# A change to a kernel

A Trainium2 kernel in raw Bass. Each change is traced through the code before it is run; then its result is given, and at the end why.

## The inputs

From the reference program:

~~~python
kernel_name = 'mk_decoder_preln_d1_seqx_r8_8abb14'
~~~

The reference program's inputs, by name, type and shape:

~~~text
x: float32 [64, 64, 128]
ctx_1024: float32 [64, 64, 128]
L0_attn_Wq: float32 [128, 128]
L0_attn_Wk: float32 [128, 32]
L0_attn_Wv: float32 [128, 32]
L0_attn_Wo: float32 [128, 128]
L0_xattn_Wq: float32 [16, 128, 64]
L0_xattn_Wk: float32 [16, 128, 64]
L0_xattn_Wv: float32 [16, 128, 64]
L0_xattn_Wo: float32 [1024, 128]
L0_ffn_Wg: float32 [128, 8]
L0_ffn_bg: float32 [8]
L0_ffn_W1: float32 [8, 128, 512]
L0_ffn_b1: float32 [8, 512]
L0_ffn_W2: float32 [8, 512, 128]
L0_ffn_b2: float32 [8, 128]
~~~

## The kernel

This version passes the check below. Parts that the changes do not touch are left out, as marked.

~~~python
import concourse.bass as bass
from concourse import mybir
from contextlib import ExitStack
FP32 = mybir.dt.float32
FP32R = mybir.dt.float32r
BF16 = mybir.dt.bfloat16
ALU = mybir.AluOpType
ACT = mybir.ActivationFunctionType
AX = mybir.AxisListType
P = 128
BATCH, SEQ, D = 64, 64, 128
STEP = 4
TOK = STEP * SEQ
TPS = TOK // P
STEPS = BATCH // STEP
TILES = BATCH * SEQ // P
# ... lines 17 to 19 left out
HALF = H2 // 2
VW = HD2 + 1
H1, G1, HD1 = 16, 4, 8
HG = H1 // G1
MAX_ROW, ALIBI_ROW = 96, 100
E, HID = 8, 512
CH = HID // P
TOPK = 2
ROWS = 2 * P
REGION = BATCH * SEQ + ROWS
RUNS = (TOPK * BATCH * SEQ + E * (ROWS - 1)) // ROWS
FULL = BATCH * SEQ // ROWS
META = D
WIDTH = D + 2
def live(i, n):
    return not isinstance(i, int) or 0 <= i < n
def wait(eng, sem, value):
    if not isinstance(value, int) or value > 0:
        eng.wait_ge(sem, value)
def cap(count, n):
    return min(count, n) if isinstance(count, int) else count
def pipeline(eng, first, last, body, ahead=2, behind=2, steps=STEPS, unroll=2):
    lo = -(-behind // unroll) * unroll
    hi = (steps - ahead) // unroll * unroll
    for s in range(first, lo):
        body(s, s % unroll)
    with eng.Fori(lo // unroll, hi // unroll) as turn:
        for n in range(unroll):
            body(unroll * turn + n, n)
    for s in range(hi, last):
        body(s, s % unroll)
class Later:
    def __init__(self, keep):
# ... lines 53 to 65 left out
        self.rows = f32r("ca_rows", 2, HALF * SEQ)
# ... lines 67 to 77 left out
def self_attention(nc, x_sb, x_dram, x_loaded, later, w, sem, sb, pb):
# ... lines 79 to 81 left out
    wq_hi, wq_lo = f32r("sa_wq_hi", HG, P), f32r("sa_wq_lo", HG, P)
    wk_hi, wk_lo = f32r("sa_wk_hi", G1, P), f32r("sa_wk_lo", G1, P)
    wv, wo = f32("sa_wv", P), f32("sa_wo", P)
    ident, ones_gd = later.ident, f32("sa_ones", 2, 32)
    q_rows, k_rows = f32("sa_q_rows", STEP * HG * SEQ), f32("sa_k_rows", STEP * G1 * SEQ)
    half, eps = f32("sa_half", TPS), f32("sa_eps", TPS)
    zeros = f32("sa_zeros", STEP * HG * SEQ)
# ... lines 89 to 91 left out
    xT, xT_hi, xT_lo = f32("sa_xT", 2, TOK), f32r("sa_xT_hi", 2, TOK), f32r("sa_xT_lo", 2, TOK)
    q_st = f32r("sa_q_st", 2, STEP, HG, SEQ)
    k_st = f32r("sa_k_st", 2, STEP, G1, SEQ)
    v_bd = f32("sa_v_bd", 2, STEP, 96)
    z = f32("sa_z", 2, 2, P)
    probs = f32("sa_probs", 2, 2, HG * SEQ)
    recip, att = f32("sa_recip", HG * SEQ), f32("sa_att", 2, HG, SEQ)
    attT = f32("sa_attT", 2, TOK)
    ps_t = pb("ps_t")
    ps_proj = [pb("ps_proj0"), pb("ps_proj1")]
    ps_s, ps_z, ps_st = pb("ps_s"), pb("ps_z"), pb("ps_st")
# ... lines 103 to 108 left out
    s_T, s_V, s_proj = sem("sa_transposed"), sem("sa_v_product"), sem("sa_qk_product")
    s_xTf, s_xThi, s_xTlo = sem("sa_xT_copied"), sem("sa_xT_hi_done"), sem("sa_xT_lo_done")
    s_vbd = sem("sa_v_placed")
    s_hi, s_lo = sem("sa_qk_hi_done"), sem("sa_qk_lo_done")
    s_S, s_max, s_Z, s_rows = sem("sa_scores"), sem("sa_max"), sem("sa_max_transposed"), sem("sa_max_rows")
    s_ST, s_exp, s_PV = sem("sa_scoresT"), sem("sa_exp_done"), sem("sa_pv_product")
# ... lines 115 to 119 left out
    for n in ("even", "odd"):
        scratch = nc.dram_tensor(f"sa_scratch_{n}", (HG, 32, STEP, SEQ), FP32).ap()
        by_batch.append(scratch.rearrange("h r b q -> r h b q"))
        by_head.append(scratch.rearrange("h r b q -> (h r) (b q)"))
    s_Wo, s_res, s_reset = sem("sa_out_product"), sem("sa_residual"), sem("sa_max_rows_reset")
    wqT, wkT, wv_raw = f32("ca_wqT", H2 // 2, P), f32("ca_wkT", H2 // 2, P), f32("ca_wv_raw", H2 * HD2)
    pick_raw, tri_raw = f32("ca_pick_raw", P), f32("ro_tri_raw", P)
    a_raw = f32("ca_a_raw", 4 * P)
    s_later, s_cleared, s_conv = sem("later_loaded"), sem("later_cleared"), sem("later_converted")
    s_aprod, s_ascaled, s_asplit = sem("ca_a_product"), sem("ca_a_scaled"), sem("ca_a_split")
    s_split = sem("sa_qk_weights_split")
    s_qk, s_rest = sem("sa_qk_weights_loaded"), sem("sa_constant_rows")
    LOADS, LATER = 7, 17
    with nc.Block() as block:
        @block.sync
        def _(sp):
            for dst, src in ((wq_raw[:, :], w["sa_wq"]), (wk_raw[:, :], w["sa_wk"])):
                sp.dma_start(dst, src).then_inc(s_qk, 16)
            for dst, src in ((ident[:, :], w["ident"]), (z[:, :, :, :], w["sa_z"]),
                             (q_rows[MAX_ROW:P, :], w["sa_q_rows"][MAX_ROW:P, :]),
                             (k_rows[MAX_ROW:P, :], w["sa_k_rows"][MAX_ROW:P, :]), (wv[:, :], w["sa_wv"]),
                             (ones_gd[:, :, :], w["sa_ones"]), (wo[:, :], w["sa_wo"])):
                sp.dma_start(dst, src).then_inc(s_wload, 16)
            rest = slice(TPS * X_PARTS[-1], TILES)
            sp.dma_start(x_sb[:, rest, :], x_dram[:, rest, :]).then_inc(x_loaded[-1], 16)
            for dst, src in ((wqT[:, :, :], w["ca_wqT"]), (wkT[:, :, :], w["ca_wkT"]), (wv_raw[:, :], w["ca_wv"]),
                             (later.mask[:, :], w["ca_mask"]), (later.own[0:8, :, :], w["ca_own"]),
                             (pick_raw[:, :], w["ca_pick"]),
                             (later.wo[:, :, :], w["ca_wo"]), (later.wg[:, :], w["ff_wg"]),
                             (later.bg[:, :, :], w["ff_bg"]), (later.index[:, :], w["ff_index"]),
                             (later.dest[:, :, :], w["ff_dest"]), (later.starts[:, :], w["ff_starts"]),
                             (tri_raw[:, :], w["ff_tri"]), (later.thresholds[:, :, :], w["ff_thresholds"]),
                             (later.upto[:, :, :], w["ff_upto"]), (later.run_no[:, :], w["ff_run_no"]),
                             (later.pad[:, :, :], w["ff_pad"])):
                sp.dma_start(dst, src).then_inc(s_later, 16)
            def body(s, par):
                if live(s - 1, STEPS):
                    wait(sp, s_att, s)
                    for b in range(STEP):
                        sp.dma_start(by_batch[1 - par][:, :, b, :], att[32 * b:32 * b + 32, 1 - par, :, :])\
                          .then_inc(s_out[1 - par], 16)
                    wait(sp, s_out[1 - par], STEP * moved(s - 1, 1 - par))
                    sp.dma_start(attT[:, 1 - par, :], by_head[1 - par]).then_inc(s_move[1 - par], 16)
            pipeline(sp, 1, STEPS + 1, body)
        @block.gpsimd
        def _(pool):
            nc.gpsimd.memset(half[:, :], -0.5).then_inc(s_zero, 1)
            nc.gpsimd.memset(v_bd[:, :, :, :], 0.0).then_inc(s_zero, 1)
            nc.gpsimd.memset(eps[:, :], EPS).then_inc(s_zero, 1)
            nc.gpsimd.memset(zeros[:, :], 0.0).then_inc(s_zero, 1)
            pool.wait_ge(s_zero, 4)
            pool.wait_ge(s_wload, 16 * LOADS)
            for st, rows in ((q_st, q_rows), (k_st, k_rows)):
                nc.gpsimd.tensor_tensor(st[MAX_ROW:P, 1, :, :, :].rearrange("p b h q -> p (b h q)"), rows[MAX_ROW:P, :],
                                        zeros[MAX_ROW:P, :], ALU.add).then_inc(s_rest, 1)
            pool.wait_ge(s_rest, 2)
            def body(s, par):
                if live(s + 2, STEPS):
                    wait(pool, s_aggr, s + 3)
                    wait(pool, s_rstd, s + 2)
                    wait(pool, s_reset, s - 1)
                    nc.gpsimd.tensor_tensor(var_eps[:, :], mean_var[:, par, :, 1], eps[:, :], ALU.add).then_inc(s_vare, 1)
                    pool.wait_ge(s_vare, s + 3)
                    nc.gpsimd.tensor_tensor(rstd[:, par, :], var_eps[:, :], half[:, :], ALU.pow).then_inc(s_rstd, 1)
                if live(s - 1, STEPS) and live(s + 1, STEPS):
                    wait(pool, s_ST, STEP * s)
                    if live(s + 2, STEPS):
                        wait(pool, s_rstd, s + 3)
                    wait(pool, s_reset, s - 1)
                    nothing = zeros[MAX_ROW:ALIBI_ROW, :]
                    nc.gpsimd.tensor_tensor(q_st[MAX_ROW:ALIBI_ROW, 1 - par, :, :, :].rearrange("p b h q -> p (b h q)"),
                                            nothing, nothing, ALU.add).then_inc(s_reset, 1)
            pipeline(pool, -2, STEPS, body)
            pool.wait_ge(s_reset, STEPS - 2)
            nc.gpsimd.memset(later.v_bd[:, :, :, :, :, :], 0.0).then_inc(s_cleared, 1)
            nc.gpsimd.memset(later.rows[0:64, :, :].bitcast(FP32), 0.0).then_inc(s_cleared, 1)
            pool.wait_ge(s_cleared, 2)
            for b in range(2):
                nc.gpsimd.memset(later.v_bd[64 * b:64 * b + 64, :, :, :, b, HD2:VW], 1.0).then_inc(s_cleared, 1)
        @block.scalar
        def _(act):
            act.wait_ge(s_wload, 16 * LOADS)
# ... lines 202 to 214 stand in the diff
                        act.wait_ge(s_zero, 4)
                    for g2 in range(2):
                        src = ps_t[64 * g2:64 * g2 + 64, :].rearrange("p (b r) -> p b r", b=STEP)[:, :, 0:32]
                        src = src.rearrange("p b (g c) -> p b g c", g=2)[:, :, :, HD1 * g2:HD1 * g2 + HD1]
                        dst = v_bd[64 * g2:64 * g2 + 64, 1 - par, :, :].rearrange("p b (g c) -> p b g c", g=2)
                        nc.scalar.copy(dst[:, :, :, HD1 * g2:HD1 * g2 + HD1], src).then_inc(s_vbd, 1)
                if b == 2 and live(s + 2, STEPS):
# ... lines 222 to 237 stand in the diff
            pipeline(act, -2, STEPS + 1, body)
            act.wait_ge(s_later, 16 * LATER)
            nc.scalar.copy(later.wv_hi[:, :], wv_raw[:, :]).then_inc(s_conv, 1)
            for c in range(4):
                act.wait_ge(s_aprod, c + 1)
                wait(act, s_asplit, 2 * c)
                nc.scalar.mul(a_raw[:, :], ps_proj[c % 2][:, :], HD2 ** -0.5).then_inc(s_ascaled, 1)
            for dst, src in ((later.pick, pick_raw), (later.tri, tri_raw)):
                nc.scalar.copy(dst[:, :], src[:, :]).then_inc(s_conv, 1)
            for buf in range(2):
                nc.scalar.copy(later.rows[64:P, buf, :], later.mask[64:P, :]).then_inc(s_conv, 1)
        @block.vector
        def _(dve):
            dve.wait_ge(s_qk, 32)
            flat = lambda t: t[:, :, :].rearrange("p a n -> p (a n)")
            for n, (raw, hi, lo, scale) in enumerate(((wq_raw, wq_hi, wq_lo, HD1 ** -0.5), (wk_raw, wk_hi, wk_lo, 1.0))):
                nc.vector.tensor_scalar(raw[:, :], raw[:, :], scale, None, ALU.mult).then_inc(s_split, 1)
                dve.wait_ge(s_split, 3 * n + 1)
                nc.vector.tensor_copy(flat(hi), raw[:, :]).then_inc(s_split, 1)
                dve.wait_ge(s_split, 3 * n + 2)
                nc.vector.tensor_tensor(flat(lo), raw[:, :], flat(hi).bitcast(FP32), ALU.subtract).then_inc(s_split, 1)
            dve.wait_ge(s_wload, 16 * LOADS)
            def fold_weights():
                dve.wait_ge(s_conv, 1)
                dve.wait_ge(s_later, 16 * LATER)
                nc.vector.tensor_tensor(later.wv_lo[:, :], wv_raw[:, :], later.wv_hi[:, :].bitcast(FP32), ALU.subtract)
                nc.vector.memset(later.ones[:, :], 1.0)
                nc.vector.tensor_copy(later.filled[:, 0, :], later.starts[:, :])
                for c in range(4):
                    dve.wait_ge(s_ascaled, c + 1)
                    heads = lambda t: t[:, :, :].rearrange("p (a b) n -> p a b n", b=2)[:, 4 * (c // 2):4 * (c // 2) + 4, c % 2, :]
                    full = a_raw[:, :].rearrange("p (a n) -> p a n", a=4)
                    nc.vector.tensor_copy(heads(later.a_hi), full).then_inc(s_asplit, 1)
                    dve.wait_ge(s_asplit, 2 * c + 1)
                    nc.vector.tensor_tensor(heads(later.a_lo), full, heads(later.a_hi).bitcast(FP32), ALU.subtract)\
# ... lines 273 to 301 stand in the diff
                    ins.then_inc(s_aggr, 1)
                if b == 0 and live(s + 2, STEPS):
                    if isinstance(s, int) and s + 2 in X_PARTS:
                        dve.wait_ge(x_loaded[X_PARTS.index(s + 2)], 16)
                    for t in range(TPS):
                        ins = nc.vector.bn_stats(stats[:, par, t, :], x_sb[:, bass.ds(TPS * (s + 2) + t, 1), :].rearrange("p a n -> p (a n)"))
                    ins.then_inc(s_stats, 1)
                if b == 0 and live(s - 3, STEPS):
                    wait(dve, s_Wo, s - 2)
                    rows = x_sb[:, bass.ds(TPS * (s - 3), TPS), :]
                    nc.vector.tensor_tensor(rows, ps_t[:, 0:TOK].rearrange("p (t n) -> p t n", t=TPS), rows, ALU.add)\
                      .then_inc(s_res, 1)
                if b == 2 and live(s + 2, STEPS):
                    wait(dve, s_rstd, s + 3)
                    for t in range(TPS):
                        ins = nc.vector.tensor_scalar(xn[:, par, t, :], x_sb[:, bass.ds(TPS * (s + 2) + t, 1), :].rearrange("p a n -> p (a n)"),
# ... lines 318 to 323 stand in the diff
                    nc.vector.reciprocal(recip[:, cols], ps_pv[1 - par][:, 256:512][:, cols]).then_inc(s_rec, 1)
                if b == 2 and live(s - 1, STEPS):
# ... lines 326 to 336 stand in the diff
                if isinstance(s, int) and s == STEPS + 1:
                    fold_weights()
            pipeline(dve, -2, STEPS + 3, body, 2, 4)
        @block.tensor
        def _(pe):
            pe.wait_ge(s_wload, 16 * LOADS)
            pe.wait_ge(s_split, 6)
            def fold_weights():
                pe.wait_ge(s_later, 16 * LATER)
                pe.wait_ge(s_lo, STEP * STEPS)
                for c in range(4):
                    wait(pe, s_ascaled, c - 1)
                    for j in range(4):
                        pair, r = 4 * (c // 2) + j, slice(64 * (c % 2), 64 * (c % 2) + 64)
                        ins = nc.tensor.matmul(ps_proj[c % 2][:, j * P:(j + 1) * P], wqT[r, pair, :], wkT[r, pair, :],
                                               start=True, stop=True)
                    ins.then_inc(s_aprod, 1)
            def slot(s, par, b):
                if isinstance(s, int) and s == 0 and b == 0:
                    pe.wait_ge(s_prep, 2)
# ... lines 357 to 378 stand in the diff
                    if b == 2:
                        wait(pe, s_att, s - 1)
                    rows = slice(32 * m, 32 * m + 32)
                    for out, weights in ((0, v_bd[:, owner, m, :]), (256, ones_gd[:, :, :].rearrange("p g c -> p (g c)"))):
                        for gp in range(2):
                            ins = nc.tensor.matmul(ps_pv[owner][rows, out:out + 256], weights[:, 32 * gp:32 * gp + 32],
                                                   probs[:, m % 2, gp, :], start=(gp == 0), stop=(gp == 1),
                                                   tile_position=(0, 32 * m), skip_group_check=True)
                    ins.then_inc(s_PV, 1)
                if b == 1 and live(s + 1, STEPS):
                    wait(pe, s_xTf, s + 2)
                    wait(pe, s_xThi, s + 2)
                    wait(pe, s_res, s - 2)
                    for m in range(STEP):
                        for g2 in range(2):
                            ins = nc.tensor.matmul(ps_t[64 * g2:64 * g2 + 64, m * P:(m + 1) * P],
                                                   xT[:, 1 - par, m * SEQ:(m + 1) * SEQ], wv[:, :], start=True, stop=True)
                    ins.then_inc(s_V, 1)
                if b == 2 and live(s + 2, STEPS):
                    wait(pe, s_xn, s + 3)
                    wait(pe, s_vbd, 2 * (s + 2))
                    for t in range(TPS):
                        ins = nc.tensor.transpose(ps_t[:, t * P:(t + 1) * P], xn[:, par, t, :], ident[:, :])
                    ins.then_inc(s_T, 1)
                if b == 3 and live(s - 2, STEPS):
                    wait(pe, s_move[par], moved(s - 2, par))
                    wait(pe, s_res, s - 2)
                    wait(pe, s_xTf, cap(s + 3, STEPS))
                    wait(pe, s_xThi, cap(s + 3, STEPS))
                    for t in range(TPS):
                        ins = nc.tensor.matmul(ps_t[:, t * P:(t + 1) * P], attT[:, par, t * P:(t + 1) * P], wo[:, :],
                                               start=True, stop=True)
                    ins.then_inc(s_Wo, 1)
                if live(n - 1, BATCH):
                    wait(pe, s_rows, n)
                    wait(pe, s_exp, n - 1)
                    for gp in range(2):
                        ins = nc.tensor.matmul(ps_st[:, gp * 256:(gp + 1) * 256],
                                               k_st[:, prev, (b - 1) % STEP, 2 * gp:2 * gp + 2, :].rearrange("p g k -> p (g k)"),
# ... lines 418 to 436 stand in the diff
                if isinstance(s, int) and s == STEPS:
                    fold_weights()
            pipeline(pe, -2, STEPS + 2, body, 2, 4)
def cross_attention_and_routing(nc, x_sb, rows_dram, later, w1, w2, b1, b2, w, sem, sb, pb):
    f32 = lambda name, *shape: sb("ca_" + name, [P, *shape], FP32)
    f32r = lambda name, *shape: sb("ca_" + name, [P, *shape], FP32R)
    a_hi, a_lo, wv_hi, wv_lo, wo = later.a_hi, later.a_lo, later.wv_hi, later.wv_lo, later.wo
    ident, mask, own, pick = later.ident, later.mask, later.own, later.pick
    v_bd, rows = later.v_bd, later.rows
    keys = f32("keys", 2, TOK)
    ctx_hi, ctx_lo = f32r("ctx_hi", 2, TOK), f32r("ctx_lo", 2, TOK)
    half, eps, zeros = f32("half", TPS), f32("eps", TPS), f32("zeros", TOK)
    stats, mean_var = f32("stats", 2, TPS, 6), f32("mean_var", 2, TPS, 2)
    var_eps, rstd = f32("var_eps", TPS), f32("rstd", 2, TPS)
    xn = f32("xn", 2, TPS, P)
    xT_hi, xT_lo = f32r("xT_hi", 2, TOK), f32r("xT_lo", 2, TOK)
    t_all = f32("t", 2, H2, TOK)
    raw = f32("raw", 2, HALF * SEQ)
    neg_max = f32("neg_max", 2, 4, 2)
    probs = f32("probs", 2, HALF, SEQ)
    recip = f32("recip", 2, 2, 2)
    o = f32("o", 2, 2, 4, HD2)
    oT = f32("oT", 2, 2, 2, 2, 2, SEQ)
    tf = lambda name, *shape: sb("rt_" + name, [P, *shape], FP32)
    count, over = tf("count", E), tf("over", E, FULL)
    runs, runs_upto, ended = tf("runs", E), tf("runs_upto", E, E), tf("ended", E)
    past, skip = tf("past", RUNS, E), tf("skip", E)
    first_row, run_expert = tf("first_row", RUNS), tf("run_expert", RUNS)
    ends = sb("rt_ends", [P, E], mybir.dt.int32)
    starts, thresholds, upto, run_no, table = later.starts, later.thresholds, later.upto, later.run_no, later.table
    s_ends, s_tabled, s_padded = sem("rt_ends_known"), sem("rt_tabled"), [sem("rt_padded_sp"), sem("rt_padded_act")]
    def write_padding(eng, experts, s_done):
        block_of = lambda first: rows_dram[bass.ds(first, ROWS), :].rearrange("(h p) n -> p h n", p=P)
        eng.wait_ge(s_ends, 1)
        for e in experts:
            end = eng.value_load(ends[0:1, e:e + 1], min_val=0, max_val=E * REGION) if e < E else E * REGION
            eng.dma_start(block_of(end), later.pad[:, :, :]).then_inc(s_done, 16)
        eng.wait_ge(s_done, 16 * len(experts))
    rf = lambda name, *shape: sb("ro_" + name, [P, *shape], FP32)
    wg, bg, index, dest = later.wg, later.bg, later.index, later.dest
    tri, ones, filled = later.tri, later.ones, later.filled
    r_stats, r_mean_var = rf("stats", TPS, 6), rf("mean_var", TPS, 2)
    r_var_eps, r_rstd, nothing = rf("var_eps", TPS), rf("rstd", TPS), rf("nothing", TPS)
    r_xn, r_xT, out_rows = rf("xn", 2, TPS, P), rf("xT", TOK), rf("rows", 2, TPS, TOPK, WIDTH)
    logits, top, shifted, expd = (rf(n, TPS, E) for n in ("logits", "top", "shifted", "expd"))
    which, which_f = sb("ro_which", [P, TPS, E], mybir.dt.uint32), rf("which_f", TPS, TOPK)
    chosen, taken = rf("chosen", TPS, TOPK, E), sb("ro_mask", [P, TPS, E], BF16)
    place, place_sel, place_f = rf("place", TPS, E), rf("place_sel", TPS, TOPK, E), rf("place_f", TPS, TOPK)
    place_u = sb("ro_place_u", [P, 2, TPS, TOPK], mybir.dt.uint32)
    total, both, den = rf("total", TPS), rf("both", TPS), rf("den", TPS)
    ps_st = [pb("st0"), pb("st1")]
    ps_p = [pb("p0"), pb("p1")]
    ps_pv = [pb("pv0"), pb("pv1")]
    ps_x, ps_m = pb("x"), pb("m")
    names = ("zeroed stats mean_var var_eps rstd xn transposed xT_hi xT_lo "
             "ctx_hi ctx_lo scores raw_copied scores_transposed max max_transposed max_rows shifted exp pv_product "
             "reciprocal normalised o_transposed o_copied out_product residual fill filled").split()
    S = {n: sem("ca_" + n) for n in names}
    s_keys = [sem("ca_keys_even"), sem("ca_keys_odd")]
    names = ("w_loaded stats mean_var var_eps rstd xn transposed xT_copied xn_copied logits "
             "sorted shifted choices chosen mask exp gating counted placing places gates dest rows_whole").split()
    R = {n: sem("ro_" + n) for n in names}
    s_sent = [sem("ro_sent_even"), sem("ro_sent_odd")]
    sent = lambda s, par: 16 * TPS * TOPK * ((s - par) // 2 + 1) if isinstance(s, int) else \
        8 * TPS * TOPK * (s - par) + 16 * TPS * TOPK
    tile_of_x = lambda t: x_sb[:, bass.ds(t, 1), :].rearrange("p a n -> p (a n)")
    with nc.Block() as block:
        @block.sync
        def _(sp):
            def body(s, par):
                if live(s + 2, STEPS):
                    wait(sp, S["scores"], 4 * (s + 1))
                    sp.dma_start(keys[:, par, :], w["ctxT"][:, bass.ds(TOK * (s + 2), TOK)]).then_inc(s_keys[par], 16)
                if isinstance(s, int) and s == 0:
                    for dst, src in ((w1[:, :, :], w["ff_w1"]), (w2[:, :, :], w["ff_w2"]), (b1[:, :, :], w["ff_b1"]),
                                     (b2[:, :, :], w["ff_b2"])):
                        sp.dma_start(dst, src).then_inc(R["w_loaded"], 16)
            pipeline(sp, -2, STEPS, body, 3, 2)
            sp.wait_ge(R["w_loaded"], 64)
            write_padding(sp, range(0, 5), s_padded[0])
        @block.gpsimd
        def _(pool):
# ... lines 519 to 522 left out
            def body(s, par):
# ... lines 524 to 546 left out
                if live(s + 2, STEPS):
# ... lines 548 to 554 left out
                    nc.gpsimd.tensor_tensor(ctx_lo[:, par, :], src, ctx_hi[:, par, :].bitcast(FP32), ALU.subtract)\
# ... lines 556 to 560 left out
        def _(act):
            def slot(s, par, u):
                n = 4 * s + u
                f = n + 4
                if live(n - 1, 4 * STEPS):
                    wait(act, S["shifted"], n)
                    wait(act, S["pv_product"], n - 2)
                    nc.scalar.activation(probs[:, (u - 1) % 2, :, :].rearrange("p h q -> p (h q)"), ps_st[(u - 1) % 2][:, :],
                                         ACT.Exp).then_inc(S["exp"], 1)
                if live(s + 1, STEPS):
                    wait(act, S["fill"], 3 * f + 1)
                    nc.scalar.copy(t_all[:, 1 - par, 4 * u:4 * u + 2, :].rearrange("p h n -> p (h n)"), ps_p[u % 2][:, :])\
                      .then_inc(S["filled"], 1)
                if u == 0 and live(s + 2, STEPS):
                    wait(act, S["transposed"], s + 3)
                    nc.scalar.copy(xT_hi[:, par, :], ps_m[:, 0:TOK]).then_inc(S["xT_hi"], 1)
                if u == 0 and live(s - 3, STEPS):
                    wait(act, R["shifted"], s - 2)
                    nc.scalar.activation(expd[:, :, :].rearrange("p t e -> p (t e)"),
                                         shifted[:, :, :].rearrange("p t e -> p (t e)"), ACT.Exp).then_inc(R["exp"], 1)
                if u == 2 and live(s - 2, STEPS):
                    wait(act, R["transposed"], s - 1)
                    nc.scalar.copy(r_xT[:, :], ps_m[:, 0:TOK]).then_inc(R["xT_copied"], 1)
                if live(s + 1, STEPS):
                    wait(act, S["fill"], 3 * f + 2)
                    nc.scalar.copy(t_all[:, 1 - par, 4 * u + 2:4 * u + 4, :].rearrange("p h n -> p (h n)"),
                                   ps_p[(u + 1) % 2][:, :]).then_inc(S["filled"], 1)
                if live(s + 1, STEPS):
                    wait(act, S["fill"], 3 * f + 3)
                    for b in range(2):
                        nc.scalar.copy(v_bd[64 * b:64 * b + 64, 1 - par, u // 2, HALF * (u % 2):HALF * (u % 2) + HALF, b, 0:HD2],
                                       ps_p[u % 2][64 * b:64 * b + 64, :].rearrange("p (h d) -> p h d", h=HALF))\
                          .then_inc(S["filled"], 1)
                if u == 2 and live(s - 2, STEPS):
# ... lines 595 to 597 left out
                    nc.scalar.copy(out_rows[:, par, :, :, 0:D], r_xn[:, par, :, :].unsqueeze(2).broadcast_to([P, TPS, TOPK, D]))\
# ... lines 599 to 605 left out
        def _(dve):
# ... lines 607 to 610 left out
            def slot(s, par, u):
# ... lines 612 to 615 left out
                if live(n, 4 * STEPS):
                    wait(dve, S["scores"], n + 1)
                    tt(raw[:, u % 2, :], ps_st[u % 2][:, :], mask[:, :], ALU.add).then_inc(S["raw_copied"], 1)
# ... lines 619 to 626 left out
                if live(n - 2, 4 * STEPS):
# ... lines 628 to 630 left out
                    dst = oT[:, m // 2, m % 2, :, :, :, :].rearrange("p j h b q -> p b j h q")
                    for b in range(2):
                        ins = nc.vector.tensor_copy(dst[:, b, :, :, :], ps_x[:, 256 * b:256 * b + 256]
                                                    .rearrange("p (j h q) -> p j h q", j=2, h=2))
                    ins.then_inc(S["o_copied"], 1)
                if u == 0 and live(s - 3, STEPS):
# ... lines 637 to 640 left out
                    tt(shifted[:, :, :], top[:, :, :], top[:, :, 0:1].broadcast_to([P, TPS, E]), ALU.subtract)\
# ... lines 642 to 689 left out
                if u == 0 and live(s + 2, STEPS):
                    wait(dve, S["xT_hi"], s + 3)
                    nc.vector.tensor_tensor(xT_lo[:, par, :], ps_m[:, 0:TOK], xT_hi[:, par, :].bitcast(FP32),
                                            ALU.subtract).then_inc(S["xT_lo"], 1)
# ... lines 694 to 705 left out
                if live(n - 1, 4 * STEPS):
# ... lines 707 to 713 left out
                    for c in range(2):
                        acc = ps_pv[c][:, 0:4 * VW].rearrange("p (a b d) -> p a b d", a=2, b=2)
                        dst = o[:, (u - 1) % 2, :, 2 * c:2 * c + 2, :].rearrange("p b a d -> p a b d")
                        ins = nc.vector.tensor_tensor(dst, acc[:, :, :, 0:HD2],
                                                      recip[:, c, :, :].unsqueeze(3).broadcast_to([P, 2, 2, HD2]), ALU.mult)
                    ins.then_inc(S["normalised"], 1)
                if live(n, 4 * STEPS):
                    wait(dve, S["max_transposed"], n + 1)
                    tt(rows[0:8, u % 2, :].rearrange("p (a n) -> p a n", a=4),
                       ps_x[0:8, 0:P].unsqueeze(1).broadcast_to([8, 4, P]), own[0:8, :, :], ALU.mult)\
                        .then_inc(S["max_rows"], 1)
                if u == 3 and live(s + 3, STEPS):
                    wait(dve, S["rstd"], s + 4)
                    for t in range(TPS):
                        ins = nc.vector.tensor_scalar(xn[:, 1 - par, t, :], tile_of_x(TPS * (s + 3) + t),
                                                      mean_var[:, 1 - par, t, 0:1], rstd[:, 1 - par, t:t + 1],
                                                      ALU.subtract, ALU.mult)
                    ins.then_inc(S["xn"], 1)
                if u == 3 and live(s - 1, STEPS):
                    wait(dve, R["rstd"], s)
                    wait(dve, R["xn_copied"], s - 2)
                    for t in range(TPS):
                        ins = nc.vector.tensor_scalar(r_xn[:, 1 - par, t, :], tile_of_x(TPS * (s - 1) + t),
                                                      r_mean_var[:, t, 0:1], r_rstd[:, t:t + 1], ALU.subtract, ALU.mult)
# ... lines 738 to 757 left out
            step(tt(count[:, :], filled[:, 0, :], starts[:, :], ALU.subtract))
# ... lines 759 to 773 left out
        def _(pe):
            def t_fill(s, par, u, i):
                bank, f = ps_p[(u + i) % 2], 4 * s + u + 4
                if i == 0:
                    wait(pe, S["filled"], 4 * f - 2)
                    wait(pe, S["xT_lo"], s + 2)
                else:
                    wait(pe, S["filled"], 4 * f)
                for j in range(2):
                    h, out = 4 * u + 2 * i + j, bank[:, j * TOK:(j + 1) * TOK]
                    nc.tensor.matmul(out, a_hi[:, h, :], xT_hi[:, 1 - par, :], start=True, stop=False)
                    nc.tensor.matmul(out, a_lo[:, h, :], xT_hi[:, 1 - par, :], start=False, stop=False)
                    ins = nc.tensor.matmul(out, a_hi[:, h, :], xT_lo[:, 1 - par, :], start=False, stop=True)
# ... lines 787 to 796 left out
            def slot(s, par, u):
                n = 4 * s + u
                tile, hh = u // 2, u % 2
                st = ps_st[u % 2]
                if live(n, 4 * STEPS):
                    wait(pe, S["filled"], 16 * (s + 1))
                    wait(pe, S["exp"], n - 1)
                    for b in range(2):
                        tok = P * tile + SEQ * b
                        ins = nc.tensor.matmul(st[64 * b:64 * b + 64, :], keys[:, par, tok:tok + SEQ],
                                               t_all[:, par, HALF * hh:HALF * hh + HALF, tok:tok + SEQ],
                                               start=True, stop=True, skip_group_check=True)
                    ins.then_inc(S["scores"], 1)
                if live(n - 1, 4 * STEPS):
                    wait(pe, S["max_rows"], n)
                    nc.tensor.matmul(ps_st[1 - u % 2][:, :], pick[:, :], rows[:, 1 - u % 2, :], start=False, stop=True,
# ... lines 813 to 837 left out
                if live(n - 1, 4 * STEPS):
# ... lines 839 to 841 left out
                    for a in range(4):
                        for h2 in range(2):
                            h = 2 * a + h2
                            ins = nc.tensor.matmul(ps_pv[a // 2][64 * h2:64 * h2 + 64, (a % 2) * 2 * VW:(a % 2 + 1) * 2 * VW],
                                                   probs[:, m % 2, h, :],
# ... lines 847 to 869 left out
                if u == 0 and live(s - 3, STEPS):
                    wait(pe, R["mask"], s - 2)
                    wait(pe, S["xT_lo"], cap(s + 3, STEPS))
# ... lines 873 to 878 left out
                if done is not None and live(done, TILES):
                    wait(pe, S["o_copied"], 2 * done + 2)
                    wait(pe, S["xT_lo"], cap(s + 3, STEPS) if u == 1 else 0)
# ... lines 882 to 896 left out
def experts(nc, rows_dram, result_dram, later, w1, w2, b1, b2, w, sem, sb, pb):
    f32 = lambda name, *shape: sb("ex_" + name, [P, *shape], FP32)
    f32r = lambda name, *shape: sb("ex_" + name, [P, *shape], FP32R)
    HALVES, SLOTS = ROWS // P, 4
    ident, table, rows = later.ident, later.table, f32("rows", SLOTS, HALVES, WIDTH)
# ... lines 902 to 904 left out
    nothing = sb("ex_nothing", [P, HALVES], mybir.dt.uint32)
    xT_hi, xT_lo = f32r("xT_hi", 2, ROWS), f32r("xT_lo", 2, ROWS)
# ... lines 907 to 909 left out
    names = ("warm nothing w1_hi w1_split w2_copied b1_copied meta transposed xT_hi xT_lo hidden gelu out "
             "summed scaled dest").split()
    S = {n: sem("ex_" + n) for n in names}
# ... lines 913 to 917 left out
    with nc.Block() as block:
        @block.sync
        def _(sp):
            def body(r, slot):
                par = slot % 2
                if live(r + 3, RUNS):
# ... lines 924 to 926 left out
                    sp.dma_start(rows[:, q, :, :], rows_dram[bass.ds(first, ROWS), :].rearrange("(h p) n -> p h n", p=P))\
# ... lines 928 to 930 left out
        def _(pool):
            nc.gpsimd.memset(nothing[:, :], 0).then_inc(S["nothing"], 1)
            pool.wait_ge(S["nothing"], 1)
            def body(r, slot):
# ... lines 935 to 946 left out
                if live(r - 2, RUNS):
                    q = (slot - 2) % SLOTS
                    for h in range(HALVES):
                        at = bass.IndirectOffsetOnAxis(ap=dest[:, q, h:h + 1], axis=0)
                        nc.gpsimd.indirect_dma_start(result_dram, at, y[:, q, h, :], None,
                                                     bounds_check=TOPK * BATCH * SEQ - 1, oob_is_err=False)\
# ... lines 953 to 955 left out
        def _(act):
            nc.scalar.activation(warm[:, :], ident[:, 0:1], ACT.Gelu_apprx_tanh).then_inc(S["warm"], 1)
            def body(r, slot):
                par = slot % 2
                if live(r + 1, RUNS):
                    wait(act, S["transposed"], r + 2)
                    wait(act, S["hidden"], CH * r)
                    nc.scalar.copy(xT_hi[:, 1 - par, :], ps_t[1 - par][:, 0:ROWS]).then_inc(S["xT_hi"], 1)
# ... lines 964 to 981 left out
        def _(dve):
            tt = nc.vector.tensor_tensor
            def body(r, slot):
# ... lines 985 to 991 left out
                if live(r + 1, RUNS):
# ... lines 993 to 997 left out
                    nc.vector.tensor_copy(gate[:, q, :], rows[:, q, :, META])
                    nc.vector.tensor_copy(going[:, q, :], rows[:, q, :, META + 1]).then_inc(S["meta"], 1)
# ... lines 1000 to 1007 left out
                    tt(w1_now[:, 1 - par, HID:2 * HID], w1_e, w1_now[:, 1 - par, 0:HID].bitcast(FP32), ALU.subtract)\
                        .then_inc(S["w1_split"], 1)
                    wait(dve, S["xT_hi"], r + 2)
                    tt(xT_lo[:, 1 - par, :], ps_t[1 - par][:, 0:ROWS], xT_hi[:, 1 - par, :].bitcast(FP32), ALU.subtract)\
                        .then_inc(S["xT_lo"], 1)
# ... lines 1013 to 1018 left out
        def _(pe):
            def body(r, slot):
                par = slot % 2
                if live(r + 1, RUNS):
                    q = (slot + 1) % SLOTS
                    wait(pe, s_rows[q], loaded(r + 1, q))
                    wait(pe, S["xT_lo"], r)
                    for h in range(HALVES):
                        ins = nc.tensor.transpose(ps_t[1 - par][:, h * P:(h + 1) * P], rows[:, q, h, 0:D], ident[:, :])
                    ins.then_inc(S["transposed"], 1)
                if live(r, RUNS):
                    wait(pe, S["w1_split"], r + 1)
                    wait(pe, S["xT_lo"], r + 1)
                    for c in range(CH):
                        wait(pe, S["gelu"], CH * (r - 1) + c + 1)
                        hi, lo = (w1_now[:, par, part * HID + c * P:part * HID + (c + 1) * P] for part in range(2))
                        for left, right in ((hi, xT_hi), (lo, xT_hi), (hi, xT_lo)):
                            ins = nc.tensor.matmul(ps_h[c][:, 0:ROWS], left, right[:, par, :],
                                                   start=left is hi and right is xT_hi, stop=right is xT_lo)
# ... lines 1038 to 1049 left out
def combine(nc, x_sb, result_dram, out_dram, sem, sb):
    PARTS = 8
    TPP = TILES // PARTS
    both = sb("co_both", [P, TILES, TOPK, D], FP32)
    s_both = [sem(f"co_loaded_{n}") for n in range(PARTS)]
    s_first, s_added, s_stored = sem("co_first_added"), sem("co_added"), sem("co_stored")
    result = result_dram[0:TOPK * BATCH * SEQ, :].rearrange("(t p k) n -> p t (k n)", p=P, k=TOPK)
# ... lines 1057 to 1079 left out
def decoder(nc, x, w, out, phases=3):
    with ExitStack() as ctx:
        x_sb = ctx.enter_context(nc.sbuf_tensor("x_sb", [P, TILES, D], FP32))
# ... lines 1083 to 1091 left out
        result_dram = nc.dram_tensor("results_by_token", (TOPK * BATCH * SEQ, D), FP32).ap()
        def stage(part, prefix, *operands):
            with ExitStack() as inner:
                sem = lambda name: inner.enter_context(nc.semaphore(name))
                sb = lambda name, shape, dt: inner.enter_context(nc.sbuf_tensor(name, shape, dt))
                pb = lambda name: inner.enter_context(nc.psum_tensor(prefix + name, [P, 512], FP32))
# ... lines 1098 to 1106 left out
        with ExitStack() as inner:
            sem = lambda name: inner.enter_context(nc.semaphore(name))
            sb = lambda name, shape, dt: inner.enter_context(nc.sbuf_tensor(name, shape, dt))
            combine(nc, x_sb, result_dram, out_dram, sem, sb)
def laid_out(inputs):
# ... lines 1112 to 1132 left out
    q_rows = np.zeros((P, STEP, HG, SEQ), f)
    q_rows[ALIBI_ROW:ALIBI_ROW + 2 * G1] = parts.reshape(2 * G1, 1, HG, 1)
    k_rows = np.zeros((P, STEP, G1, SEQ), f)
# ... lines 1136 to 1157 left out
    arrays["ctxT"] = np.asarray(inputs["ctx_1024"]).reshape(BATCH * SEQ, D).T
# ... lines 1159 to 1172 left out
    pad[:, :, META + 1] = TOPK * BATCH * SEQ + np.arange(ROWS).reshape(-1, P).T
# ... lines 1174 to 1179 left out
def kernel(**inputs):
# ... lines 1181 to 1188 left out
    out = nc.dram_tensor("out_x", (BATCH, SEQ, D), FP32, kind="ExternalOutput").ap()
# ... lines 1190 to 1192 left out
~~~

## The check

Each version is built for the chip and then run in the instruction-level simulator with its race detector on. The run must end, and the outputs must be finite and agree with the reference within bounds. A version can fail by a data race, a semaphore race, a deadlock, NaN or inf, wrong values, a read of memory that it has not written, or a refusal by the build. The simulator fills memory that was never written with NaN and refuses most reads of bytes that still belong to an earlier tile.

## Change 1, to the kernel above

~~~diff
--- before.py
+++ after.py
@@ -202,13 +202,28 @@
             for st, rows in ((q_st, q_rows), (k_st, k_rows)):
                 nc.scalar.copy(st[MAX_ROW:P, 0, :, :, :].rearrange("p b h q -> p (b h q)"),
                                rows[MAX_ROW:P, :]).then_inc(s_prep, 1)
+            def high_part(s, par, b):
+                wait(act, s_proj, STEP * (s + 1) + b + 1)
+                if b == 0:
+                    wait(act, s_ST, STEP * s)
+                st = (q_st, k_st)[b // 2]
+                dst = st[0:96, 1 - par, :, 2 * (b % 2):2 * (b % 2) + 2, :].rearrange("p b h q -> p h b q")
+                nc.scalar.copy(dst, ps_proj[b % 2][0:96, :].rearrange("p (h b q) -> p h b q", h=2, b=STEP))\
+                  .then_inc(s_hi, 1)
             def slot(s, par, b):
                 n = STEP * s + b
+                if live(n - 2, BATCH):
+                    wait(act, s_ST, n - 1)
+                    nc.scalar.activation(probs[:, b % 2, :, :].rearrange("p g n -> p (g n)"), ps_st[:, :],
+                                         ACT.Exp).then_inc(s_exp, 1)
                 if live(n - 1, BATCH):
                     buf = par if b else 1 - par
                     wait(act, s_Z, n)
                     nc.scalar.copy(q_st[MAX_ROW:P, buf, (b - 1) % STEP, :, :].rearrange("p h q -> p (h q)"),
                                    ps_z[MAX_ROW:P, 0:256]).then_inc(s_rows, 1)
+                if live(s + 1, STEPS):
+                    for unit in ((), (0, 1), (2,), (3,))[b]:
+                        high_part(s, par, unit)
                 if b == 1 and live(s + 1, STEPS):
                     wait(act, s_V, s + 2)
                     if isinstance(s, int) and s == -1:
@@ -222,16 +237,6 @@
                     wait(act, s_T, s + 3)
                     nc.scalar.copy(xT[:, par, :], ps_t[:, 0:TOK]).then_inc(s_xTf, 1)
                     nc.scalar.copy(xT_hi[:, par, :], ps_t[:, 0:TOK]).then_inc(s_xThi, 1)
-                if live(n - 1, BATCH):
-                    wait(act, s_ST, n)
-                    nc.scalar.activation(probs[:, (b - 1) % 2, :, :].rearrange("p g n -> p (g n)"), ps_st[:, :],
-                                         ACT.Exp).then_inc(s_exp, 1)
-                if live(s + 1, STEPS):
-                    wait(act, s_proj, n + STEP + 1)
-                    st = (q_st, k_st)[b // 2]
-                    dst = st[0:96, 1 - par, :, 2 * (b % 2):2 * (b % 2) + 2, :].rearrange("p b h q -> p h b q")
-                    nc.scalar.copy(dst, ps_proj[b % 2][0:96, :].rearrange("p (h b q) -> p h b q", h=2, b=STEP))\
-                      .then_inc(s_hi, 1)
             def body(s, par):
                 for b in range(STEP):
                     slot(s, par, b)
@@ -273,29 +278,23 @@
                         .then_inc(s_asplit, 1)
             def slot(s, par, b):
                 n = STEP * s + b
-                u = n + STEP - 1
                 if b == 1 and live(s + 2, STEPS):
                     dve.wait_ge(s_stats, s + 3)
-                def low_part():
-                    if live(u, STEP * STEPS):
-                        st, rows = ((q_st, 64), (q_st, 64), (k_st, 32), (k_st, 32))[(b - 1) % STEP]
-                        buf = 1 - par if b else par
-                        j = (b - 1) % 2
-                        wait(dve, s_hi, u + 1)
-                        dst = st[rows:rows + 32, buf, :, 2 * j:2 * j + 2, :].rearrange("p b h q -> p h b q")
-                        nc.vector.tensor_tensor(dst, ps_proj[j][rows:rows + 32, :].rearrange("p (h b q) -> p h b q", h=2, b=STEP),
-                                                dst.bitcast(FP32), ALU.subtract).then_inc(s_lo, 1)
+                def low_part(b):
+                    st, rows, j = (q_st, k_st)[b // 2], (64, 32)[b // 2], b % 2
+                    wait(dve, s_hi, STEP * (s + 1) + b + 1)
+                    dst = st[rows:rows + 32, 1 - par, :, 2 * j:2 * j + 2, :].rearrange("p b h q -> p h b q")
+                    nc.vector.tensor_tensor(dst, ps_proj[j][rows:rows + 32, :].rearrange("p (h b q) -> p h b q", h=2, b=STEP),
+                                            dst.bitcast(FP32), ALU.subtract).then_inc(s_lo, 1)
                 def maxima():
                     if live(n, BATCH):
                         wait(dve, s_S, n + 1)
                         nc.vector.tensor_reduce(z[:, b % 2, :, MAX_ROW:MAX_ROW + G1],
                                                 ps_s[:, :].rearrange("p (a g k) -> p a g k", a=2, g=G1),
                                                 axis=AX.X, op=ALU.max, negate=True).then_inc(s_max, 1)
-                if b == 0:
-                    low_part()
                 maxima()
-                if b:
-                    low_part()
+                if b == 1 and live(s + 1, STEPS):
+                    low_part(0)
                 if b == 1 and live(s + 2, STEPS):
                     for t in range(TPS):
                         ins = nc.vector.bn_aggr(mean_var[:, par, t, :], stats[:, par, t, :])
@@ -318,6 +317,13 @@
                                                       mean_var[:, par, t, 0:1], rstd[:, par, t:t + 1],
                                                       ALU.subtract, ALU.mult)
                     ins.then_inc(s_xn, 1)
+                if b == 3 and live(s + 2, STEPS):
+                    wait(dve, s_xThi, s + 3)
+                    wait(dve, s_xTf, s + 3)
+                    nc.vector.tensor_tensor(xT_lo[:, par, :], xT[:, par, :], xT_hi[:, par, :].bitcast(FP32),
+                                            ALU.subtract).then_inc(s_xTlo, 1)
+                if b and live(s + 1, STEPS):
+                    low_part(b)
                 if b in (1, 2) and live(s - 1, STEPS):
                     wait(dve, s_PV, STEP * s)
                     cols = slice(P * (b - 1), P * b)
@@ -326,11 +332,6 @@
                     wait(dve, s_rec, 2 * s)
                     nc.vector.tensor_tensor(att[:, 1 - par, :, :].rearrange("p h q -> p (h q)"), ps_pv[1 - par][:, 0:256],
                                             recip[:, :], ALU.mult).then_inc(s_att, 1)
-                if b == 3 and live(s + 2, STEPS):
-                    wait(dve, s_xThi, s + 3)
-                    wait(dve, s_xTf, s + 3)
-                    nc.vector.tensor_tensor(xT_lo[:, par, :], xT[:, par, :], xT_hi[:, par, :].bitcast(FP32),
-                                            ALU.subtract).then_inc(s_xTlo, 1)
             def body(s, par):
                 for b in range(STEP):
                     slot(s, par, b)
@@ -357,22 +358,30 @@
                     pe.wait_ge(s_rest, 2)
                 n = STEP * s + b
                 prev = par if b else 1 - par
+                if live(n, BATCH):
+                    wait(pe, s_lo, STEP * (s + 1))
+                    wait(pe, s_reset, s - 1)
+                    for a in range(2):
+                        ins = nc.tensor.matmul(ps_s[:, a * 256:(a + 1) * 256],
+                                               q_st[:, par, b, 2 * a:2 * a + 2, :].rearrange("p h q -> p (h q)"),
+                                               k_st[:, par, b, :, :].rearrange("p g k -> p (g k)"), start=True, stop=True)
+                    ins.then_inc(s_S, 1)
                 if live(n - 1, BATCH):
                     wait(pe, s_max, n)
                     for a in range(2):
                         ins = nc.tensor.transpose(ps_z[:, a * P:(a + 1) * P], z[:, (b - 1) % 2, a, :], ident[:, :])
                     ins.then_inc(s_Z, 1)
-                def scores():
-                    if live(n, BATCH):
-                        wait(pe, s_lo, STEP * (s + 1))
-                        wait(pe, s_reset, s - 1)
-                        for a in range(2):
-                            ins = nc.tensor.matmul(ps_s[:, a * 256:(a + 1) * 256],
-                                                   q_st[:, par, b, 2 * a:2 * a + 2, :].rearrange("p h q -> p (h q)"),
-                                                   k_st[:, par, b, :, :].rearrange("p g k -> p (g k)"), start=True, stop=True)
-                        ins.then_inc(s_S, 1)
-                if b:
-                    scores()
+                if live(s + 1, STEPS):
+                    wait(pe, s_xTlo, s + 2)
+                    wait(pe, s_lo, n + STEP - 1)
+                    hi, lo = ((wq_hi, wq_lo), (wk_hi, wk_lo))[b // 2]
+                    for j in range(2):
+                        h = 2 * (b % 2) + j
+                        out = ps_proj[b % 2][:, j * TOK:(j + 1) * TOK]
+                        nc.tensor.matmul(out, hi[:, h, :], xT_hi[:, 1 - par, :], start=True, stop=False)
+                        nc.tensor.matmul(out, lo[:, h, :], xT_hi[:, 1 - par, :], start=False, stop=False)
+                        ins = nc.tensor.matmul(out, hi[:, h, :], xT_lo[:, 1 - par, :], start=False, stop=True)
+                    ins.then_inc(s_proj, 1)
                 if live(n - 2, BATCH):
                     m, owner = (b - 2) % STEP, par if b >= 2 else 1 - par
                     wait(pe, s_exp, n - 1)
@@ -418,19 +427,6 @@
                                                q_st[:, prev, (b - 1) % STEP, :, :].rearrange("p h q -> p (h q)"),
                                                start=True, stop=True)
                     ins.then_inc(s_ST, 1)
-                if b == 0:
-                    scores()
-                if live(s + 1, STEPS):
-                    wait(pe, s_xTlo, s + 2)
-                    wait(pe, s_lo, n + STEP - 1)
-                    hi, lo = ((wq_hi, wq_lo), (wk_hi, wk_lo))[b // 2]
-                    for j in range(2):
-                        h = 2 * (b % 2) + j
-                        out = ps_proj[b % 2][:, j * TOK:(j + 1) * TOK]
-                        nc.tensor.matmul(out, hi[:, h, :], xT_hi[:, 1 - par, :], start=True, stop=False)
-                        nc.tensor.matmul(out, lo[:, h, :], xT_hi[:, 1 - par, :], start=False, stop=False)
-                        ins = nc.tensor.matmul(out, hi[:, h, :], xT_lo[:, 1 - par, :], start=False, stop=True)
-                    ins.then_inc(s_proj, 1)
             def body(s, par):
                 for b in range(STEP):
                     slot(s, par, b)
~~~

### Trace

1. The hunks in order.
 - ACT: adds `high_part`. The exp moves from item n-1 to item n-2 and to the head of the slot. The high copies are regrouped as `((), (0, 1), (2,), (3,))[b]`, placed ahead of the V copies and xT copies. Touches q_st, k_st, ps_proj, ps_st, probs, s_exp, s_hi.
 - DVE: `low_part(b)` is rewritten. Unit 0 comes right after `maxima()` at b=1, and units 1 to 3 come later in slots 1 to 3. The xT_lo subtract moves ahead of them. Touches ps_proj, q_st, k_st, s_lo, s_xTlo.
 - PE: the scores matmul into ps_s moves to the head of the slot, before `wait(pe, s_max, n)`. The projection moves ahead of PV and ST. Touches ps_s, ps_z, ps_proj, s_S, s_Z, s_proj.

2. Does start-up progress? With s=-2, DVE does bn_stats, bn_aggr and xn; PE transposes at b=2, ACT copies xT, and DVE makes xT_lo at b=3, so s_xTlo=1. With s=-1:
 - PE b=0 waits `s_xTlo` 1 and `s_lo` -4+4-1=-1 (skipped); s_proj=1.
 - PE b=1 waits s_lo 0 (skipped); s_proj=2, then V with s_xTf 1.
 - ACT b=1 takes units 0 and 1 (s_proj 1 and 2), then the V copies (s_V 1), so s_vbd=2.
 - DVE b=1 does low 0 (s_hi 1), bn_aggr, low 1 (s_hi 2).
 - PE b=2 waits s_lo 1, giving s_proj=3; its transposes then wait s_xn 2 and s_vbd 2, and xn is issued before low 2.
 - ACT b=2 takes unit 2 and then s_T 2. b=3 is alike, with s_lo=4 at the end.
 Nothing waits in a circle.

3. Do the projection banks hold? PE unit b of step s goes to `ps_proj[b % 2]` after s_lo reaches 4s+b+3. Units are numbered 4(s+1)+b+1, so 4s+b+3 is the low part of unit b-2, the last user of that bank. Its low part had waited for its high copy. The writes are ordered.

4. Does the delayed exp keep its buffers? ACT slot n waits s_ST n-1, which is ST of item n-2, issued by PE in slot n-1. PE in slot n waits s_exp n-1 for PV of item n-2 and again before ST of item n-1 overwrites ps_st. `probs[:, b % 2]` has the parity of n-2, as has PV's `m % 2`. The previous reader, PV of n-4, was issued before ST of n-2. The last exps are items 62 and 63 in slots 64 and 65, and ACT's body runs through s=16. The buffers hold.

5. Do the high copies overwrite live operands? Unit 0 waits s_ST 4s, so ST of item 4s-1, the last reader of the other q_st/k_st buffer, is done. Scores of 4s-1 were issued earlier still on PE, and matmuls complete in program order. Units 1 to 3 follow on the same ACT queue.

6. Is ps_s protected? It is one bank: `ps_s, ps_z, ps_st = pb("ps_s"), ...`, each `[P, 512]` FP32, 2 KiB. Each scores group writes all 512 columns, and DVE reads all of them in `tensor_reduce(z..., ps_s[:, :]...)`, incrementing s_max. Scores n may therefore start only after maxima n-1, that is s_max >= n. Formerly `wait(pe, s_max, n)` stood ahead of `scores()` in every slot. Now the head of the slot has only `wait(pe, s_lo, STEP * (s + 1))` and `wait(pe, s_reset, s - 1)`.

7. Could s_lo stand in for it? At b=0 it does. For n=4, s_lo must reach 8, which is `low_part(3)` in DVE slot (0,3), placed after `maxima()` of item 3 on a strict FIFO queue. At b=1 the threshold is the same 4(s+1), already met one slot before.

8. Run n=0 and n=1 by hand.
 - PE slot (0,0): s_prep 2, s_rest 2, s_lo 4, then scores 0, s_S=1. `live(-1, BATCH)` is false, so no s_max wait.
 - Projection: s_xTlo 2, incremented in DVE slot (-1,3), and s_lo 3, already past. `live(-2)` is false, there is no PV, and ST is skipped. V, transpose and Wo belong to b=1, 2, 3.
 - PE slot (0,1): s_lo 4 is already met, s_reset -1 is skipped. Scores 1 writes ps_s with start=True.
 - Only afterwards comes `wait(pe, s_max, 1)`.
 DVE meanwhile performs maxima 0 after `wait(dve, s_S, 1)`. No PE wait since scores 0 depends on it. The projection's six matmuls in between give only time.

9. Does a middle trip differ? n=4s+1 needs s_max 4s+1. After its scores, slot (s,0) waits s_max 4s, s_xTlo s+2 (incremented in DVE slot (s-1,3)), s_lo 4s+3, s_exp 4s-1, s_rows 4s, s_exp 4s-1 again. Rows 4s and exp 4s-1 concern items up to 4s-1. None concerns maxima 4s, so the gap repeats in every step. At b=3, n=4s+3 needs maxima 4s+2. Slot (s,2)'s projection waits s_lo 4s+5, which is low 0 in DVE slot (s,1), before maxima 4s+2. Its transposes wait s_xn s+3, issued in DVE slot (s,2) after that maxima, so while `live(s + 2, STEPS)` holds the slot is covered. At b=2, n=4s+2, V in slot (s,1) waits only xT copies and s_res; the projection waits s_lo 4s+4. Maxima 4s+1 is again uncovered.

10. What does the chip say? The Trainium skill's PSUM page has a TensorE write against a VectorE read of one bank and quadrant, with nothing between, as a collision; guarding must go by bank and quadrant with semaphores. Here the bytes are even the same.

11. Remaining places. ps_z: Z of n-1 follows s_rows n-1, waited in slot n-1 ahead of ST, so the ACT read is done. z: maxima n writes z[n%2], last read by Z of n-2. DVE reaches it after s_S n+1, and scores n now follow Z of n-2 from the previous slot, so this holds. xT_lo of step s+2 goes to `par`, whose readers ran in body s-1, before the transpose behind s_xThi.

12. Weighing: start-up does not hang, operands and shapes stay legal, and no name is new in memory. The first fault is at n=1: scores 1 overwrites ps_s with no order against maxima 0. It is missing from the code on every schedule, so a race detector should report it before wrong maxima could matter. The forecast is a data race on the ps_s bank.

Verdict before the run: it fails with a data race (chance of passing: 4 in 100).

### Result

The version failed with a data race.

~~~text
PsumBankConflict: PSUM bank conflict (core 0): DVE READ(sa_ps_s) and the earlier PE WRITE(sa_ps_s) both use PSUM bank 3, partitions 0-31, and nothing orders them: the earlier instruction is PE instruction #46 and engine DVE is only synchronized with PE instructions through #38.
Prior Instruction I-995 :  PE Matmult out=[dt.float32@sa_ps_s_set+256:[[512, 128], [1, 256]]] in=[dt.float32r@sa_k_st_set+256:[[2048, 128], [1, 256]], dt.float32r@sa_q_st_set+384:[[2048, 128], [1, 128]]] start_tensor_calc=True stop_tensor_calc=True tile_size=(128, 128) tile_position=(0, 0)  update:S[sa_scores]++1
Current Instruction I-552 : DVE TensorReduce wait:S[sa_scores]>=1 out=[dt.float32@sa_z_set+96:[[512, 128], [128, 2], [1, 4]]] in=[dt.float32@sa_ps_s_set:[[512, 128], [64, 8], [1, 64]]] op=AluOpType.max axis=AxisListType.X negate=True  update:S[sa_max]++1
~~~

## Trying a fix

Step 8 found this: I-995 (PE #46), reading q_st+384 and k_st+256, is the second matmul of scores 1. I-552, maxima 0, is synchronized with PE only through #38 and reads the same bank 3. Step 6 gives the missing condition, s_max at n before scores n.

~~~diff
--- before.py
+++ after.py
@@ -361,4 +361,5 @@
                 if live(n, BATCH):
                     wait(pe, s_lo, STEP * (s + 1))
+                    wait(pe, s_max, n)
                     wait(pe, s_reset, s - 1)
                     for a in range(2):
~~~

Scores n now start only after maxima n-1 has read ps_s, in every slot. Maxima n-1 needs only scores n-1 and earlier work, so no circle forms. The later s_max wait stays for item 63, transposed when scores are no longer live. The late ps_t reuse by Wo is still ordered behind the V copies through PV's s_exp wait. The remaining risk is a fault in left-out lines that the first one hid. Chance of passing: 90 in 100.

The patched version passed the check.

The pass confirms that making scores n wait for `s_max` n orders the `ps_s` reuse in the simulator; the patched version was not run on a chip. The patch cures the fault, with no more order than one bank requires. It gives up overlap of scores n with maxima n-1, while the scores still precede the Z transposes. The added line serves every slot, and no printed line shows another place to mend.

## Why change 1 failed

The case turns on one bank reused per item: its next writer must wait for the last reader. Before the change `wait(pe, s_max, n)` stood ahead of `scores()` and gave that order. The Trainium skill's PSUM page requires semaphores by bank and quadrant. A chip would be exposed too: a collision error and wrong read data if they overlap, or maxima taken from item 1's scores if the read comes late (not run).

The trace in hindsight. Steps 6 to 8 decided it and hold: the lost `s_max` order, the threshold met one slot early, then n=1 by hand. Step 9's claim that the gap repeats at b=1 and b=2 agrees with the PE waits printed between the kernel and the diff, but no run shows it. The patched version's pass bears out the start-up, projection-bank, delayed-exp and high-copy closures of steps 2 to 5 for the simulator only.

To carry over. When a producer is moved ahead of a neighbouring block on an in-order queue, list the waits of that block and test whether one was the producer's only guard for reusing the buffer that it writes, here one PSUM bank. Test it at a slot where per-step thresholds such as `STEP * (s + 1)` are already met.
